# A change to a kernel

A Trainium2 kernel in raw Bass for eight cores. Each change is traced through the code before it is run; then its result is given, and at the end why.

## The inputs

From the reference program:

~~~python
kernel_name = 'mk_prb_d1_jaxref_2048_a9c745'
~~~

The reference program's inputs, by name, type and shape, before any split over the cores:

~~~text
L0_attn_x: float32 [2, 8192, 2048]
L0_attn_Wq: float32 [2048, 2048]
L0_attn_bq: float32 [2048]
L0_attn_Wk: float32 [2048, 512]
L0_attn_bk: float32 [512]
L0_attn_Wv: float32 [2048, 512]
L0_attn_bv: float32 [512]
L0_attn_Wo: float32 [2048, 2048]
L0_attn_bo: float32 [2048]
L0_ffn_wq_gate: int32 [5632, 2048]
L0_ffn_s_gate: float32 [5632]
L0_ffn_wq_up: int32 [5632, 2048]
L0_ffn_s_up: float32 [5632]
L0_ffn_wq_down: int32 [2048, 5632]
L0_ffn_s_down: float32 [2048]
~~~

## The kernel

This version passes the check below. Parts that the changes do not touch are left out, as marked.

~~~python
import collections
import contextlib
import math
import numpy as np
import concourse.bass as bass
import concourse.mybir as mybir
from concourse.bass_utils import run_bass_kernel_spmd
F32 = mybir.dt.float32
BF16 = mybir.dt.bfloat16
U8 = mybir.dt.uint8
AF = mybir.ActivationFunctionType
ALU = mybir.AluOpType
AX = mybir.AxisListType
T = 8192
D = 2048
OWN = 2048
NCH = 16
NHT = 44
NSLOT = 5
EXPS = 1.0 / math.sqrt(128.0)
LN_EPS = 1e-5
UNITS = [(s, h) for s in range(4) for h in range(16)]
PAIRS = [(u, p) for u, (s, _) in enumerate(UNITS) for p in range(8 * (s + 1))]
PAIR_NO = {up: i for i, up in enumerate(PAIRS)}
RING = [(s, g, j) for s in range(4) for g in range(4) for j in range(s + 1)]
RING_NO = {c: n for n, c in enumerate(RING)}
JOB_MM = {"T": 8, "K": 16, "V": 16, "KN": 4, "CK": 1, "Q": 16, "QN": 4, "CQ": 1, "AT": 4, "WO": 16}
JOB_COST = {"T": 2.5, "K": 16, "V": 16, "KN": 4, "CK": 1, "Q": 16, "QN": 4, "CQ": 1, "AT": 1.2, "WO": 16}
# ... lines 29 to 75 left out
def schedule():
# ... lines 77 to 79 left out
    at = [0]
    pending = collections.deque()
    done = set()
    def small(job):
        seq.append(("J", job, 0, JOB_MM[job[0]]))
        done.add(job)
        return JOB_COST[job[0]]
# ... lines 87 to 93 left out
        m0 = at[0]
        m1 = min(16, m0 + max(1, n), inside[0][0] if inside else 16)
        seq.append(("J", job, m0, m1))
        at[0] = m1
# ... lines 98 to 102 left out
    def flush(job, i):
        while job not in done:
            step_job(16, i)
    def left_to(mark):
        total = 0.0
        for n, (job, inside) in enumerate(bg):
            total += (16 - (at[0] if n == 0 else 0)) * cost[job]
            total += sum(JOB_COST[j[0]] for _, j in inside)
            if job == mark:
                return total
        return 0.0
    def blocked(units_done):
        if not bg:
            return True
        job = bg[0][0]
        return job[0] == "Q" and job[1] > 0 and (job[1] - 1) * 16 + job[2] >= units_done
# ... lines 119 to 126 left out
    for i, (u, p) in enumerate(PAIRS):
# ... lines 128 to 132 left out
        per = max(0.0, left_to(marker[s]) - extra * (15 - h)) / steps
# ... lines 134 to 140 left out
        if i + 2 < len(PAIRS):
            s2, h2 = UNITS[PAIRS[i + 2][0]]
            if PAIRS[i + 2][1] == 0 and h2 % 4 == 0:
                flush(("CQ", s2, h2 // 4), i)
            seq.append(("S", i + 2))
        seq.append(("AV", i))
        if p == npairs - 1:
            units_done += 1
            pending.append((i + 3, u))
    while bg:
        step_job(16, len(PAIRS) + 9)
    seq.append(("F",))
    while pending:
        small(("AT", pending.popleft()[1], 0))
    for o in range(16):
        seq.append(("J", ("WO", o, 3), 0, 16))
    return seq
SEQ = schedule()
JOB_NO = {}
JOB_BANK = {}
BANK_JOBS = ([], [])
_bank, _open = 0, False
for _it in SEQ:
    if _it[0] != "J":
        continue
    _job, _m0, _m1 = _it[1:]
    if JOB_MM[_job[0]] == 16:
        if _m0 == 0:
            _bank = 1 - _bank
        _open = _m1 < 16
    if _m0 == 0:
        if JOB_MM[_job[0]] == 16:
            _b = _bank
        elif _open:
# ... lines 175 to 178 left out
        JOB_BANK[_job] = (_b, len(BANK_JOBS[_b]))
        BANK_JOBS[_b].append(_job)
SEQ_END = {it[1]: x for x, it in enumerate(SEQ) if it[0] == "J" and it[3] == JOB_MM[it[1][0]]}
SEQ_AV = {it[1]: x for x, it in enumerate(SEQ) if it[0] == "AV"}
WO_LIST = [j for j in JOB_NO if j[0] == "WO"]
WO_NO = {j: n for n, j in enumerate(WO_LIST)}
ROPE_LIST = [j for j in sorted(SEQ_END, key=SEQ_END.get) if j[0] in ("K", "Q")]
ROPE_NO = {j: n for n, j in enumerate(ROPE_LIST)}
WOW_NO = {(o, 0): o for o in range(16)}
WOW_NO.update({(o, 1): 16 + o for o in range(16)})
def wow_buf(k):
    if k < 16:
        return k % 2, k // 2
    b = (k - 14) % 4
    return b, (k - 16) // 4
def ring_last_pair(n):
    s, g, j = RING[n]
    return PAIR_NO[(16 * s + 4 * g + 3, 8 * j + 7)]
def ring_trigger():
    at = {}
    for n, (s, g, j) in enumerate(RING):
        x = SEQ_END[("K", 4 * j + 3, 3)]
        if n >= NSLOT:
            x = max(x, SEQ_AV[ring_last_pair(n - NSLOT)])
        at.setdefault(x, []).append(n)
    return at
RING_AT = ring_trigger()
def build_program():
    nc = bass.Bass("TRN2", target_bir_lowering=False)
    x_in = nc.dram_tensor("x_perm", [T, D], F32, kind="ExternalInput").ap()
    x_own = nc.dram_tensor("x_ownT", [16, 128, OWN], F32, kind="ExternalInput").ap()
    wq = nc.dram_tensor("wq_t", [128, 16, 2048], F32, kind="ExternalInput").ap()
    wk = nc.dram_tensor("wk_t", [128, 8192], F32, kind="ExternalInput").ap()
    wv = nc.dram_tensor("wv_t", [128, 8192], F32, kind="ExternalInput").ap()
    wo = nc.dram_tensor("wo_t", [128, 16, 2048], F32, kind="ExternalInput").ap()
    cst_in = nc.dram_tensor("cst", [128, 148], F32, kind="ExternalInput").ap()
    wg_d = nc.dram_tensor("wg8", [128, 44, 2048], U8, kind="ExternalInput").ap()
    wu_d = nc.dram_tensor("wu8", [128, 44, 2048], U8, kind="ExternalInput").ap()
    wd_d = nc.dram_tensor("wd8", [128, 16, 44 * 128], U8, kind="ExternalInput").ap()
    ktab_in = nc.dram_tensor("ktab", [16, 128, 1024], F32, kind="ExternalInput").ap()
    qtab_in = nc.dram_tensor("qtab", [4, 128, 1024], F32, kind="ExternalInput").ap()
    idm_in = nc.dram_tensor("idm", [128, 256], F32, kind="ExternalInput").ap()
    out = nc.dram_tensor("out", [16, 128, OWN], F32, kind="ExternalOutput").ap()
    kt_scr = nc.dram_tensor("kt_scr", [4, 128, T], BF16, kind="Internal").ap()
    v_scr = nc.dram_tensor("v_scr", [4, 128, 64, 129], BF16, kind="Internal").ap()
    xo_scr = nc.dram_tensor("xo_scr", [16, 128, OWN], BF16, kind="Internal").ap()
    ft_scr = nc.dram_tensor("ft_scr", [16, 128, OWN], BF16, kind="Internal").ap()
    acc_scr = nc.dram_tensor("acc_scr", [16, 128, OWN], F32, kind="Internal").ap()
    wq_scr = nc.dram_tensor("wq_scr", [128, 16, 2048], BF16, kind="Internal").ap()
    wo_scr = nc.dram_tensor("wo_scr", [128, 16, 2048], BF16, kind="Internal").ap()
    xo_pv = xo_scr.rearrange("a p c -> p a c")
    ft_pv = ft_scr.rearrange("a p c -> p a c")
    def at(name, off, shape, dt):
        return nc.alloc_sbuf_tensor_at(name, shape, dt, offset=off).ap()
    top = [16896]
    def take(name, shape, dt):
        size = int(np.prod(shape[1:])) * {F32: 4, BF16: 2, U8: 1}[dt]
        ap = at(name, top[0], shape, dt)
        top[0] += (size + 31) & ~31
        return ap
    R1 = top[0]
    wkb = take("wkb", [128, 8192], BF16)
# ... lines 241 to 245 left out
    R2 = top[0]
    xoT = take("xoT", [128, 16, 512], BF16)
    wqb = [take(f"wqb{i}", [128, 2048], BF16) for i in range(2)]
    xnb = [take(f"xnb{i}", [128, D], BF16) for i in range(2)]
    R3 = top[0]
    kring = [take(f"kring{i}", [128, 2048], BF16) for i in range(NSLOT)]
    vring = [take(f"vring{i}", [128, 16, 129], BF16) for i in range(NSLOT)]
    qt = take("qt", [128, 16 * 512], BF16)
    ptb = [take(f"ptb{i}", [128, 2, 512], BF16) for i in range(4)]
# ... lines 255 to 262 left out
    R3_END = top[0]
    assert R2 - R1 == 90112 and R3 - R2 == 32768
    QT = R3 + NSLOT * (4096 + 4128)
    cst = take("cst_s", [128, 148], F32)
# ... lines 267 to 285 left out
    lnv = take("lnv", [128, 1], F32)
    eps_c = take("eps_c", [128, 1], F32)
    cb_c = take("cb_c", [128, 1], F32)
    ccol = take("ccol", [128, 16], F32)
    assert top[0] <= 229376, top[0]
    xe = [at(f"xe{i}", R3 + 8192 * i, [128, D], F32) for i in range(4)]
    idm_f = at("idm_f", R3 + 32768, [128, 256], F32)
    WST = [QT, QT + 8192, QT + 16384, R2, R2 + 8192, R2 + 16384, QT, QT + 8192]
    wst = [at(f"wst{i}", WST[i], [128, 2048], F32) for i in range(8)]
    xbuf = [xb[0], xb[1]] + xe + [xb[j % 2] for j in range(6, 64)]
    feat = [at(f"feat{i}", R1 + 16384 * i, [128, 16, 512], BF16) for i in range(4)]
    ost = [at(f"ost{i}", R1 + 65536 + 2048 * i, [128, 512], F32) for i in range(3)]
    WOB = [R1 + 71680, R1 + 75776, R3, R3 + 4096 * NSLOT]
    wob = [at(f"wob{i}", WOB[i], [128, 2048], BF16) for i in range(4)]
    xt = [at(f"xt{i}", R1 + 81920 + 2048 * i, [128, 512], F32) for i in range(3)]
    gu = at("gu", R1, [128, NHT, 1024], BF16)
    xnf = at("xnf", R2, [128, 16, 1024], BF16)
    FW = [QT, R3 + 4096]
    wg8 = [at(f"wg8_{i}", FW[i], [128, 2048], U8) for i in range(2)]
    wu8 = [at(f"wu8_{i}", FW[i] + 2048, [128, 2048], U8) for i in range(2)]
    wgb = [at(f"wgb{i}", FW[i] + 4096, [128, 2048], BF16) for i in range(2)]
    wub = [at(f"wub{i}", FW[i] + 8192, [128, 2048], BF16) for i in range(2)]
    fgo = [at(f"fgo{i}", R3 + 24608 + 2048 * i, [128, 512], F32) for i in range(4)]
    wd8 = [at("wd8_0", R3 + 32800, [128, 44 * 128], U8), at("wd8_1", R3 + 16384, [128, 44 * 128], U8)]
    wdb = [at(f"wdb{i}", QT + 12288 + 11264 * i, [128, 44 * 128], BF16) for i in range(2)]
    acc = [at(f"acc{i}", R3 + 2048 * i, [128, 512], F32) for i in range(2)]
    dst = [at("dst0", R3 + 22016, [128, 512], F32), at("dst1", R3 + 38432, [128, 512], F32)]
    assert R3 + 40480 <= QT and QT + 12288 + 2 * 11264 <= R3_END
    P = nc.alloc_psum_tensor("P", [128, 4096], F32).ap()
    BK = [P[:, 512 * i: 512 * (i + 1)] for i in range(8)]
    BKH = [b.bitcast(BF16) for b in BK]
    SB = [P[:, 1024 * i: 1024 * (i + 1)].rearrange("p (t c) -> p t c", t=2) for i in range(2)]
    AVQ = P[:, 2048:2048 + 684].rearrange("p (a c) -> p a c", a=4)
    with contextlib.ExitStack() as stack:
        def sem(name):
            return stack.enter_context(nc.semaphore(name))
        s_id = sem("ident_ld")
        s_const = sem("const_ld")
        s_prep = sem("const_ready")
        s_vones = sem("v_ones")
        s_wst = [sem(f"wkv_ld{i}") for i in range(6)]
        s_wkv = sem("wkv_cast")
        s_x_ld = [sem(f"x_ld{i}") for i in range(2)]
        s_xe_ld = [sem(f"xe_ld{i}") for i in range(4)]
        s_ktab = sem("ktab_ld")
        s_qtab = sem("qtab_ld")
        s_wq_ld = [sem(f"wq_ld{i}") for i in range(2)]
        s_wqb_ld = [sem(f"wq_bf_ld{i}") for i in range(2)]
        s_wob_ld = [sem(f"wo_bf_ld{i}") for i in range(4)]
        s_wqst = [sem(f"wq_st{i}") for i in range(2)]
        s_wost = [sem(f"wo_st{i}") for i in range(2)]
        s_ring = [sem(f"ring_ld{i}") for i in range(NSLOT)]
        s_var = sem("variance")
        s_lnv = sem("ln_variance")
        s_rstd = sem("rstd")
        s_xn = sem("xn")
        s_seq = sem("vector_order")
        s_bgmm = [sem(f"bg_mm{i}") for i in range(2)]
        s_bgev = [sem(f"bg_free{i}") for i in range(2)]
        s_rope = sem("roped")
        s_ksq = sem("k_squares")
        s_qsq = sem("q_squares")
# ... lines 348 to 352 left out
        s_cc = sem("c_ready")
        s_own = sem("own_copied")
        s_kst = [sem(f"k_st{i}") for i in range(2)]
        s_vst = [sem(f"v_st{i}") for i in range(2)]
        s_vst0 = [sem(f"v_st_first{i}") for i in range(2)]
        s_xost = sem("own_st")
        s_s = sem("scores")
        s_p = sem("p_ready")
        s_m = sem("p_masked")
        s_av = sem("av_pair")
        s_att = sem("att_ready")
        s_fst = [sem(f"feat_st{i}") for i in range(2)]
        s_feat = [sem(f"feat_ld{i}") for i in range(3)]
        s_wo_ld = [sem(f"wo_ld{i}") for i in range(2)]
        s_xt = [sem(f"xt_ld{i}") for i in range(3)]
        s_ost = [sem(f"acc_st{i}") for i in range(3)]
# ... lines 369 to 383 left out
        def bank_of(job):
            return 6 + JOB_BANK[job][0]
        def job_done(e, job):
            b, k = JOB_BANK[job]
            e.wait_ge(s_bgmm[b], k + 1)
        def roped(e, *job):
            e.wait_ge(s_rope, ROPE_NO[job] + 1)
        def job_evicted(e, *jobs):
            for b in range(2):
                n = max([JOB_BANK[j][1] + 1 for j in jobs if JOB_BANK[j][0] == b], default=0)
                if n:
                    e.wait_ge(s_bgev[b], n)
        def store_v(e, a, b):
            job_evicted(e, ("V", a, b))
            e.dma_start(out=v_scr[:, :, 4 * a + b, :].rearrange("g p c -> p g c"),
                        in_=vst[b % 2][:, :, :]).then_inc((s_vst if a else s_vst0)[b % 2], 16)
        def v_buffer_free(e, a, b):
            n = 4 * a + b
            if 2 <= n < 6:
                e.wait_ge(s_vst0[b % 2], 16 * (n // 2))
            elif n >= 6:
                e.wait_ge(s_vst[b % 2], 16 * ((n - 4) // 2))
        def x_loaded(e, j):
            if 2 <= j < 6:
                e.wait_ge(s_xe_ld[j - 2], 16)
            else:
                e.wait_ge(s_x_ld[j % 2], 16 if j < 2 else 16 * ((j - 6) // 2 + 2))
        def kv_stored(e, g, r):
            e.wait_ge(s_kst[g % 2], 16 * (2 * r + g // 2 + 1))
            for i in range(2):
                e.wait_ge(s_vst0[i], 32)
                if r:
                    e.wait_ge(s_vst[i], 32 * r)
        def on_scalar(job):
            return (job[0] == "V" and job[1] < 4) or (job[0] == "T" and job[1] < 16 and job[2] == 1)
        LAST_JOBS = sorted(JOB_NO, key=JOB_NO.get)[-2:]
        NPAIR = len(PAIRS)
        EARLY = PAIR_NO[(59, 31)]
        def sync_program(e):
            def load_wo(k):
                b, o = wow_buf(k)[0], k % 16
                e.wait_ge(s_wost[o % 2], 16 * (o // 2 + 1))
                e.dma_start(out=wob[b][:], in_=wo_scr[:, o]).then_inc(s_wob_ld[b], 16)
            def store_out(m, tc):
                c0 = m // 16 * 1024 + tc * 512
                e.wait_ge(s_dev, 2 * m + tc + 1)
                e.dma_start(out=out[m % 16][:, c0:c0 + 512], in_=dst[tc][:]
                            ).then_inc(s_out[tc], 16)
            e.dma_start(out=xb[0][:], in_=x_in[0:128, :]).then_inc(s_x_ld[0], 16)
            e.dma_start(out=idm_f[:], in_=idm_in[:, :]).then_inc(s_id, 16)
            def load_wkv(i):
                src = wv if i < 4 else wk
                e.dma_start(out=wst[i][:], in_=src[:, 2048 * (i % 4):2048 * (i % 4 + 1)]
                            ).then_inc(s_wst[i % 6], 16)
            def load_x(j):
                e.dma_start(out=xbuf[j][:], in_=x_in[128 * j:128 * (j + 1), :]).then_inc(
                    s_xe_ld[j - 2] if 2 <= j < 6 else s_x_ld[j % 2], 16)
# ... lines 441 to 453 left out
            for j in range(6, 8):
                e.wait_ge(s_xn, j - 5)
                load_x(j)
            e.dma_start(out=qtab[:], in_=qtab_in[0]).then_inc(s_qtab, 16)
            for x, it in enumerate(SEQ):
                if it[0] == "J":
                    job, m0, m1 = it[1:]
                    kind, a, b = job
                    if m1 == JOB_MM["T"] and kind == "T" and b == 0 and 8 <= a + 3 < 64:
                        e.wait_ge(s_xn, a + 2)
                        e.dma_start(out=xb[(a + 1) % 2][:],
                                    in_=x_in[(a + 3) * 128:(a + 4) * 128, :]
                                    ).then_inc(s_x_ld[(a + 1) % 2], 16)
                    if m0 == 0 and kind == "Q" and a == 0:
                        e.wait_ge(s_wq_ld[b % 2], 16 * (b // 2 + 1))
                        e.dma_start(out=wq_scr[:, b], in_=wqb[b % 2][:]).then_inc(s_wqst[b % 2], 16)
                    if m0 == 0 and kind == "WO" and b == 0:
                        e.wait_ge(s_wo_ld[a % 2], 16 * (a // 2 + 1))
                        e.dma_start(out=wo_scr[:, a], in_=wob[a % 2][:]).then_inc(s_wost[a % 2], 16)
                    if m0 == 0 and kind == "WO":
                        w = WO_NO[job]
                        for v in range(3) if w == 0 else [w + 2] if w + 2 < 64 else []:
                            if v >= 3:
                                job_evicted(e, WO_LIST[v - 3])
                            elif v == 2:
                                roped(e, "Q", 3, 15)
                            else:
                                roped(e, "K", 15, 3)
                            o, st = WO_LIST[v][1:]
                            e.dma_start(out=xt[v % 3][:], in_=x_own[o][:, st * 512:(st + 1) * 512]
                                        ).then_inc(s_xt[v % 3], 16)
                    if m1 == JOB_MM[kind] and kind == "Q" and 16 <= 16 * a + b + 2 < 64:
                        n = 16 * a + b + 2
                        e.wait_ge(s_wqst[n % 2], 128)
                        job_done(e, job)
                        e.dma_start(out=wqb[n % 2][:], in_=wq_scr[:, n % 16]
                                    ).then_inc(s_wqb_ld[n % 2], 16)
                    if m1 == JOB_MM[kind] and kind == "WO" and (b == 3 or (b == 2 and a >= 14)):
                        k = a + (20 if b == 3 else 4)
                        if k < 32:
                            job_done(e, job)
                            load_wo(k)
                    if m1 == JOB_MM[kind]:
                        if kind == "K":
                            n = 4 * a + b
                            roped(e, "K", a, b)
                            e.dma_start(out=kt_scr[b][:, a * 512:(a + 1) * 512],
                                        in_=ktst[n % 2][:]).then_inc(s_kst[n % 2], 16)
                            if b == 3 and a + 1 < NCH:
                                e.dma_start(out=ktab[:], in_=ktab_in[a + 1]).then_inc(s_ktab, 16)
                        elif kind == "V":
                            if a:
                                store_v(e, a, b)
                        elif kind == "KN" and a % 4 == 3:
                            s = a // 4
                            roped(e, "K", a, 3)
                            e.wait_ge(s_own, a + 1)
                            e.dma_start(out=xo_pv[:, :, s * 512:(s + 1) * 512],
                                        in_=xoT[:, :, :]).then_inc(s_xost, 16)
                            if s == 3:
                                for i in range(2):
                                    e.wait_ge(s_fst[0], 128 * (i + 1))
                                    e.wait_ge(s_fst[1], 128 * (i + 1))
                                    e.dma_start(out=feat[i][:, :, :],
                                                in_=ft_pv[:, :, i * 512:(i + 1) * 512]
                                                ).then_inc(s_feat[i], 16)
                        elif kind == "Q" and b == 15:
                            if a < 3:
                                roped(e, "Q", a, 15)
                                e.dma_start(out=qtab[:], in_=qtab_in[a + 1]).then_inc(s_qtab, 16)
                            else:
                                job_done(e, job)
                                e.wait_ge(s_xost, 64)
                                e.dma_start(out=xnf[:, :, :], in_=xo_pv[:, :, 0:1024]
                                            ).then_inc(s_xnf, 16)
                        elif kind == "AT" and a < 48:
                            job_evicted(e, job)
                            s, h = UNITS[a]
                            e.dma_start(out=ft_scr[h][:, s * 512:(s + 1) * 512],
                                        in_=fstg[a % 2][:]).then_inc(s_fst[a % 2], 16)
                            if a == 47:
                                e.wait_ge(s_fst[0], 384)
                                e.wait_ge(s_fst[1], 384)
                                job_done(e, ("K", 15, 3))
                                e.dma_start(out=feat[2][:, :, :], in_=ft_pv[:, :, 1024:1536]
                                            ).then_inc(s_feat[2], 16)
                        elif kind == "WO":
                            w = WO_NO[job]
                            job_evicted(e, job)
                            e.dma_start(out=acc_scr[a][:, b * 512:(b + 1) * 512],
                                        in_=ost[w % 3][:]).then_inc(s_ost[w % 3], 16)
                if it == ("AV", EARLY):
                    e.wait_ge(s_av, EARLY + 1)
                    load_wo(16)
# ... lines 548 to 551 left out
                    e.wait_ge(s_av, NPAIR)
                    e.dma_start(out=wg8[1][:], in_=wg_d[:, 1]).then_inc(s_g_ld[1], 16)
                    e.dma_start(out=wu8[1][:], in_=wu_d[:, 1]).then_inc(s_u_ld[1], 16)
                for n in RING_AT.get(x, ()):
                    s, g, j = RING[n]
                    if n >= NSLOT:
                        e.wait_ge(s_av, ring_last_pair(n - NSLOT) + 1)
                    else:
                        e.wait_ge(s_prep, 2)
                    kv_stored(e, g, 4 * j + 3)
                    e.dma_start(out=kring[n % NSLOT][:],
                                in_=kt_scr[g][:, j * 2048:(j + 1) * 2048]
                                ).then_inc(s_ring[n % NSLOT], 16)
                    e.dma_start(out=vring[n % NSLOT][:, :, :],
                                in_=v_scr[g][:, 16 * j:16 * j + 16, :]
                                ).then_inc(s_ring[n % NSLOT], 16)
            for F in range(2):
                if F:
                    e.wait_ge(s_u, 88)
                    e.dma_start(out=xnf[:, :, :], in_=xo_pv[:, :, 1024:2048]
                                ).then_inc(s_xnf, 16)
                for ht in range(NHT):
# ... lines 574 to 600 left out
            e.wait_ge(s_out[1], 512)
        def gpsimd_program(e):
            for i in range(2):
                e.memset(vst[i][:, :, 128:129], 1.0).then_inc(s_vones, 1)
            masked = 0
            def load_wo(k):
                b = wow_buf(k)[0]
                e.dma_start(out=wob[b][:], in_=wo[:, k % 16]).then_inc(s_wo_ld[b], 16)
            for x, it in enumerate(SEQ):
                if it[0] == "S":
                    i = it[1]
                    u, p = PAIRS[i]
                    s, h = UNITS[u]
                    em = 2 * p - 16 * s
                    if em >= 0:
                        if em % 4 == 2:
                            if i >= 4:
                                e.wait_ge(s_av, i - 3)
                            e.memset(ptb[i % 4][:, :, 128 * (em // 4):32 * em], 0.0)
                        e.wait_ge(s_p, i + 1)
                        if masked == 0:
                            e.wait_ge(s_prep, 2)
                        masked += 1
                        e.tensor_tensor(out=ptb[i % 4][:, :, 32 * em:32 * em + 64],
                                        in0=ptb[i % 4][:, :, 32 * em:32 * em + 64],
                                        in1=maskb[:, :, :], op=ALU.mult).then_inc(s_m, 1)
                elif it[0] == "J" and it[3] == JOB_MM[it[1][0]]:
                    kind, a, b = it[1]
                    if kind == "V" and a == 0:
                        store_v(e, a, b)
                    elif kind == "K" and b == 3:
                        if a == 0:
                            e.wait_ge(s_wkv, 8)
                            e.dma_start(out=wqb[0][:], in_=wq[:, 0]).then_inc(s_wq_ld[0], 16)
                            e.dma_start(out=wqb[1][:], in_=wq[:, 1]).then_inc(s_wq_ld[1], 16)
                        job_evicted(e, *[("T", 4 * a + t, hf) for t in range(4) for hf in range(2)])
                        if a % 4 == 0 and a:
                            job_done(e, ("Q", a // 4 - 1, 15))
                            e.wait_ge(s_xost, 16 * (a // 4))
                        e.tensor_copy(
                            out=xoT[:, :, (a % 4) * 128:(a % 4 + 1) * 128].rearrange(
                                "p a (t c) -> p a t c", t=4),
                            in_=xnT[a % 2].rearrange("p a (t c) -> p a t c", t=4)[:, :, :, 0:32]
                        ).then_inc(s_own, 1)
                    elif kind == "Q":
                        q = 16 * a + b
                        if q + 2 < 16:
                            job_done(e, it[1])
                            e.wait_ge(s_wqst[q % 2], 16 * (q // 2 + 1))
                            e.dma_start(out=wqb[q % 2][:], in_=wq[:, q + 2]
                                        ).then_inc(s_wq_ld[q % 2], 16)
                        if q == 48:
                            e.wait_ge(s_xn, 64)
                            load_wo(0)
                            load_wo(1)
                    elif kind == "CQ":
                        e.wait_ge(s_crt, 4 * a + b + 1)
                        if a:
                            e.wait_ge(s_p, PAIR_NO[(16 * (a - 1) + 4 * b + 3, 8 * a - 1)] + 1)
                        e.tensor_scalar(out=ccol[:, 4 * b:4 * b + 4], in0=croot[:], scalar1=-1.0,
                                        scalar2=None, op0=ALU.mult).then_inc(s_cc, 1)
                    elif kind == "WO" and b == 2 and a + 2 < 16:
                        job_done(e, it[1])
                        e.wait_ge(s_wost[a % 2], 16 * (a // 2 + 1))
                        load_wo(a + 2)
        def vector_program(e):
            count = [0]
            def mark(ins):
                count[0] += 1
                ins.then_inc(s_seq, 1)
            def settle(e):
                e.wait_ge(s_seq, count[0])
# ... lines 673 to 680 left out
            def ln_stats(j):
                i = j % 2
                x_loaded(e, j)
                for k in range(4):
                    st = e.bn_stats(out=stats[i][:, k, :], in_=xbuf[j][:, 512 * k:512 * (k + 1)])
                mark(st)
                settle(e)
                e.bn_aggr(out=mv[i][:], in_=stats[i].rearrange("p a c -> p (a c)")
                          ).then_inc(s_var, 1)
            def ln_norm(j):
                i = j % 2
                e.wait_ge(s_rstd, j + 1)
                if j >= 2:
                    job_done(e, ("T", j - 2, 1))
                e.tensor_scalar(out=xnb[i][:], in0=xbuf[j][:], scalar1=mv[i][:, 0:1],
                                scalar2=rstd[i][:], op0=ALU.subtract,
                                op1=ALU.mult).then_inc(s_xn, 1)
            def cast_gate_up(n):
                pp = n % 2
                e.wait_ge(s_g_ld[pp], 16 * (n // 2 + 1))
                if n >= 2:
                    e.wait_ge(s_u, 2 * (n - 1))
                e.tensor_scalar(out=wgb[pp][:], in0=wg8[pp][:], scalar1=-128.0, scalar2=None,
                                op0=ALU.add).then_inc(s_gc, 1)
                e.wait_ge(s_u_ld[pp], 16 * (n // 2 + 1))
                e.tensor_scalar(out=wub[pp][:], in0=wu8[pp][:], scalar1=-128.0, scalar2=None,
                                op0=ALU.add).then_inc(s_uc, 1)
            def cast_down(m):
                e.wait_ge(s_d_ld[m % 2], 16 * (m // 2 + 1))
                if m >= 2:
                    e.wait_ge(s_dm, 2 * (m - 1))
                e.tensor_scalar(out=wdb[m % 2][:], in0=wd8[m % 2][:], scalar1=-128.0,
                                scalar2=None, op0=ALU.add).then_inc(s_dc, 1)
# ... lines 714 to 756 left out
            for x, it in enumerate(SEQ):
# ... lines 758 to 785 left out
                if kind == "T":
                    j, r = a, a // 4
                    if not on_scalar(job):
                        if r >= 2 and j % 4 == 0 and b == 0:
                            job_done(e, ("K", r - 2, 3))
                            e.wait_ge(s_own, r - 1)
                        job_done(e, job)
                        e.tensor_copy(out=xnT[r % 2][:, 8 * b:8 * b + 8,
# ... lines 794 to 848 left out
                elif kind == "AT":
# ... lines 850 to 853 left out
                    if a >= 48:
                        if a == 48:
                            job_done(e, ("K", 15, 3))
                            e.wait_ge(s_own, 16)
                        dest = feat[3][:, a - 48, :]
                    else:
                        if a >= 2:
                            e.wait_ge(s_fst[a % 2], 16 * (a // 2))
                        dest = fstg[a % 2][:]
                    e.tensor_scalar(out=dest, in0=BKH[bank][:, 0:512], scalar1=bvs[:, g:g + 1],
# ... lines 864 to 909 left out
        def scalar_program(e):
            def root(j):
                e.wait_ge(s_var, j + 1)
                e.activation(out=lnv[:], in_=mv[j % 2][:, 1:2], func=AF.Ln, bias=eps_c[:]
                             ).then_inc(s_lnv, 1)
                e.wait_ge(s_lnv, j + 1)
                e.activation(out=rstd[j % 2][:], in_=lnv[:], func=AF.Exp, scale=-0.5
                             ).then_inc(s_rstd, 1)
            def cast_wkv(i):
                e.wait_ge(s_wst[i % 6], 16 * (i // 6 + 1))
                dest = wvb if i < 4 else wkb
                e.activation(out=dest[:, 2048 * (i % 4):2048 * (i % 4 + 1)], in_=wst[i][:],
                             func=AF.Identity).then_inc(s_wkv, 1)
            root(0)
            cast_wkv(0)
            for x, it in enumerate(SEQ):
# ... lines 926 to 949 left out
                elif it[0] == "J" and it[3] == JOB_MM[it[1][0]]:
# ... lines 951 to 963 left out
                    elif kind == "T" and on_scalar(job):
                        r = a // 4
                        if r >= 2 and a % 4 == 0:
                            job_done(e, ("K", r - 2, 3))
                            e.wait_ge(s_own, r - 1)
                        job_done(e, job)
                        e.activation(out=xnT[r % 2][:, 8 * b:8 * b + 8,
# ... lines 971 to 997 left out
        def tensor_program(e):
# ... lines 999 to 1028 left out
            for x, it in enumerate(SEQ):
                if it[0] == "S":
# ... lines 1031 to 1037 left out
                    if p % 8 == 0 and h % 4 == 0:
                        e.wait_ge(s_ring[n % NSLOT], 32 * (n // NSLOT + 1))
                    if i >= 2:
                        e.wait_ge(s_p, i - 1)
                    for t in range(2):
                        kt = (2 * p + t) % 16
                        mm = e.matmul(out=SB[i % 2][:, t, c0:512],
                                      lhsT=kring[n % NSLOT][:, kt * 128:(kt + 1) * 128],
                                      rhs=qt[:, h * 512 + c0:(h + 1) * 512], start=True, stop=True)
                    mm.then_inc(s_s, 1)
                elif it[0] == "AV":
                    i = it[1]
                    u, p = PAIRS[i]
                    s, h = UNITS[u]
                    em = 2 * p - 16 * s
                    n = RING_NO[(s, h // 4, p // 8)]
                    if p == 0 and u:
                        e.wait_ge(s_att, u)
# ... lines 1056 to 1060 left out
                    for t in range(2):
                        kt = (2 * p + t) % 16
                        for qi in range(max(em, 0) // 4, 4):
                            mm = e.matmul(out=AVQ[:, qi, 0:129],
                                          lhsT=ptb[i % 4][:, t, qi * 128:(qi + 1) * 128],
                                          rhs=vring[n % NSLOT][:, kt, :],
                                          start=(p == 0 and t == 0 and qi in (0, 3)),
                                          stop=(em + t == 4 * qi + 3), skip_group_check=True)
# ... lines 1069 to 1072 left out
                else:
                    job, m0, m1 = it[1:]
                    kind, a, b = job
                    bank = bank_of(job)
                    which, k = JOB_BANK[job]
                    if m0 == 0 and k:
                        job_evicted(e, BANK_JOBS[which][k - 1])
                    if m0 == 0:
                        if kind == "T" and b == 0:
                            e.wait_ge(s_xn, a + 1)
                        elif kind == "V":
                            job_evicted(e, ("T", 4 * a + b, 0), ("T", 4 * a + b, 1))
                        elif kind == "K" and b == 0:
                            job_evicted(e, *[("T", 4 * a + t, hf)
                                             for t in range(4) for hf in range(2)])
                        elif kind == "KN":
                            e.wait_ge(s_ksq, 4 * (a + 1))
                        elif kind == "CK":
                            e.wait_ge(s_dgk, 4 * a + 4)
                        elif kind == "Q":
                            q = 16 * a + b
                            if a == 0:
                                e.wait_ge(s_wq_ld[b % 2], 16 * (b // 2 + 1))
                            else:
                                e.wait_ge(s_wqb_ld[b % 2], 16 * ((q - 16) // 2 + 1))
                            if b == 0:
                                e.wait_ge(s_own, 4 * (a + 1))
                        elif kind == "QN":
                            e.wait_ge(s_qsq, 16 * a + 4 * b + 4)
                        elif kind == "CQ":
                            e.wait_ge(s_dgq, 4 * a + b + 1)
                        elif kind == "AT":
                            e.wait_ge(s_att, a + 1)
                        elif kind == "WO":
                            wb, use = wow_buf(WOW_NO[(a, 0 if b < 3 else 1)])
                            if b < 3:
                                e.wait_ge(s_wo_ld[wb], 16 * (use + 1))
                            else:
                                e.wait_ge(s_wob_ld[wb], 16 * (use + 1))
                            if a == 0 and b < 3:
                                e.wait_ge(s_feat[b], 16)
                            if a == 0 and b == 3:
                                job_evicted(e, *[("AT", u, 0) for u in range(48, 64)])
                    for m in range(m0, m1):
                        first, last = m == 0, m == JOB_MM[kind] - 1
                        if kind == "T":
                            dt = 8 * b + m
# ... lines 1120 to 1127 left out
                        elif kind == "V":
                            if a == 0 and m % 4 == 0:
                                e.wait_ge(s_wkv, 1 + m // 4)
                            mm = e.matmul(out=BK[bank], lhsT=xnT[a % 2][:, m, b * 128:(b + 1) * 128],
                                          rhs=wvb[:, 512 * m:512 * (m + 1)], start=first, stop=last)
                        elif kind in ("KN", "QN"):
                            mm = e.matmul(out=P[0:4, 512 * bank:512 * (bank + 1)],
                                          lhsT=onehot[:, m, :], rhs=sqb[m][:],
                                          start=first, stop=last)
                        elif kind == "CK":
                            mm = e.matmul(out=BK[bank][:, 0:4], lhsT=ones4[:], rhs=dgk[:],
                                          start=True, stop=True)
                        elif kind == "CQ":
                            mm = e.matmul(out=BK[bank][:, 0:4], lhsT=ones4[:], rhs=dgq[:],
                                          start=True, stop=True)
                        elif kind == "Q":
                            mm = e.matmul(out=BK[bank],
                                          lhsT=wqb[b % 2][:, m * 128:(m + 1) * 128],
                                          rhs=xoT[:, m, :], start=first, stop=last)
                        elif kind == "AT":
                            mm = e.transpose(out=BKH[bank][:, m * 128:(m + 1) * 128],
                                             in_=attb[a % 2][:, m * 128:(m + 1) * 128],
                                             identity=ident_bf[:])
                        else:
                            wb = wow_buf(WOW_NO[(a, 0 if b < 3 else 1)])[0]
                            mm = e.matmul(out=BK[bank],
                                          lhsT=wob[wb][:, m * 128:(m + 1) * 128],
                                          rhs=feat[b][:, m, :], start=first, stop=last)
                    if m1 == JOB_MM[kind]:
                        mm.then_inc(s_bgmm[which], 1)
            for F in range(2):
# ... lines 1159 to 1185 left out
        blk.tensor(tensor_program)
    return nc
_ROPE_BASE = 1000000.0
def _rope_tables(positions):
    inv = 1.0 / _ROPE_BASE ** (np.arange(0, 64, dtype=np.float64) * 2.0 / 128.0)
    ang = inv[:, None] * np.asarray(positions, dtype=np.float64)[None, :]
    cos, sin = np.cos(ang), np.sin(ang)
    return np.concatenate([np.concatenate([cos, cos], axis=0),
                           np.concatenate([sin, -sin], axis=0)], axis=1).astype(np.float32)
def host_inmaps(L0_attn_x, L0_attn_Wq, L0_attn_bq, L0_attn_Wk, L0_attn_bk,
# ... lines 1196 to 1198 left out
    x = np.asarray(L0_attn_x, dtype=np.float32)
    wq = np.asarray(L0_attn_Wq, dtype=np.float32)
    wk = np.asarray(L0_attn_Wk, dtype=np.float32)
    wv = np.asarray(L0_attn_Wv, dtype=np.float32)
# ... lines 1203 to 1213 left out
    def tiled(w):
        return np.ascontiguousarray(
            w.reshape(16, 128, 16, 128).transpose(1, 2, 0, 3)).reshape(128, 16, 2048)
# ... lines 1217 to 1250 left out
def kernel(**inputs):
    in_maps = host_inmaps(**inputs)
    nc = build_program()
    res = run_bass_kernel_spmd(nc, in_maps, core_ids=list(range(8)))
    full = np.empty((2, T, D), dtype=np.float32)
    for cid in range(8):
        b, c = cid // 4, cid % 4
        full[b, c::4] = np.asarray(res.results[cid]["out"]).reshape(D, OWN).T
    return full
# ... lines 1260 to 1263 left out
~~~

## The check

Each version is built for the chip and then run in the instruction-level simulator with its race detector on. The run must end, and the outputs must be finite and agree with the reference within bounds. A version can fail by a data race, a semaphore race, a deadlock, NaN or inf, wrong values, a read of memory that it has not written, or a refusal by the build. The simulator fills memory that was never written with NaN and refuses most reads of bytes that still belong to an earlier tile.

## Change 1, to the kernel above

~~~diff
--- before.py
+++ after.py
@@ -194,13 +194,33 @@
 def ring_last_pair(n):
     s, g, j = RING[n]
     return PAIR_NO[(16 * s + 4 * g + 3, 8 * j + 7)]
+def seq_columns():
+    total, at = 0, []
+    for it in SEQ:
+        at.append(total)
+        if it[0] == "S":
+            total += 1024
+        elif it[0] == "AV":
+            total += 1032
+        elif it[0] == "J":
+            total += (it[3] - it[2]) * (512 if JOB_MM[it[1][0]] == 16 else 128)
+    return at
+SEQ_COLS = seq_columns()
+RING_AHEAD = 81920
 def ring_trigger():
     at = {}
+    first_use = {RING_NO[(s, h // 4, p // 8)]: i for i, (u, p) in reversed(list(enumerate(PAIRS)))
+                 for s, h in [UNITS[u]]}
+    seq_s = {it[1]: x for x, it in enumerate(SEQ) if it[0] == "S"}
     for n, (s, g, j) in enumerate(RING):
         x = SEQ_END[("K", 4 * j + 3, 3)]
         if n >= NSLOT:
             x = max(x, SEQ_AV[ring_last_pair(n - NSLOT)])
+        need = seq_s[first_use[n]]
+        while SEQ_COLS[x + 1] < SEQ_COLS[need] - RING_AHEAD:
+            x += 1
         at.setdefault(x, []).append(n)
+    assert all(x > SEQ_END[("Q", 0, 15)] for x, ns in at.items() if NSLOT - 1 in ns)
     return at
 RING_AT = ring_trigger()
 def build_program():
@@ -292,6 +312,8 @@
     idm_f = at("idm_f", R3 + 32768, [128, 256], F32)
     WST = [QT, QT + 8192, QT + 16384, R2, R2 + 8192, R2 + 16384, QT, QT + 8192]
     wst = [at(f"wst{i}", WST[i], [128, 2048], F32) for i in range(8)]
+    wq0 = [wqb[0], wqb[1], at("wq0_2", R3 + 4096 * (NSLOT - 1), [128, 2048], BF16),
+           at("wq0_3", R3 + 4096 * NSLOT + 4128 * (NSLOT - 1), [128, 2048], BF16)]
     xbuf = [xb[0], xb[1]] + xe + [xb[j % 2] for j in range(6, 64)]
     feat = [at(f"feat{i}", R1 + 16384 * i, [128, 16, 512], BF16) for i in range(4)]
     ost = [at(f"ost{i}", R1 + 65536 + 2048 * i, [128, 512], F32) for i in range(3)]
@@ -329,10 +351,10 @@
         s_xe_ld = [sem(f"xe_ld{i}") for i in range(4)]
         s_ktab = sem("ktab_ld")
         s_qtab = sem("qtab_ld")
-        s_wq_ld = [sem(f"wq_ld{i}") for i in range(2)]
+        s_wq_ld = [sem(f"wq_ld{i}") for i in range(4)]
         s_wqb_ld = [sem(f"wq_bf_ld{i}") for i in range(2)]
         s_wob_ld = [sem(f"wo_bf_ld{i}") for i in range(4)]
-        s_wqst = [sem(f"wq_st{i}") for i in range(2)]
+        s_wqst = [sem(f"wq_st{i}") for i in range(4)]
         s_wost = [sem(f"wo_st{i}") for i in range(2)]
         s_ring = [sem(f"ring_ld{i}") for i in range(NSLOT)]
         s_var = sem("variance")
@@ -422,7 +444,11 @@
         def sync_program(e):
             def load_wo(k):
                 b, o = wow_buf(k)[0], k % 16
-                e.wait_ge(s_wost[o % 2], 16 * (o // 2 + 1))
+                if k < 18:
+                    e.wait_ge(s_wost[o % 2], 16 * (o // 2 + 1))
+                else:
+                    e.wait_ge(s_wost[0], 128)
+                    e.wait_ge(s_wost[1], 128)
                 e.dma_start(out=wob[b][:], in_=wo_scr[:, o]).then_inc(s_wob_ld[b], 16)
             def store_out(m, tc):
                 c0 = m // 16 * 1024 + tc * 512
@@ -464,12 +490,6 @@
                         e.dma_start(out=xb[(a + 1) % 2][:],
                                     in_=x_in[(a + 3) * 128:(a + 4) * 128, :]
                                     ).then_inc(s_x_ld[(a + 1) % 2], 16)
-                    if m0 == 0 and kind == "Q" and a == 0:
-                        e.wait_ge(s_wq_ld[b % 2], 16 * (b // 2 + 1))
-                        e.dma_start(out=wq_scr[:, b], in_=wqb[b % 2][:]).then_inc(s_wqst[b % 2], 16)
-                    if m0 == 0 and kind == "WO" and b == 0:
-                        e.wait_ge(s_wo_ld[a % 2], 16 * (a // 2 + 1))
-                        e.dma_start(out=wo_scr[:, a], in_=wob[a % 2][:]).then_inc(s_wost[a % 2], 16)
                     if m0 == 0 and kind == "WO":
                         w = WO_NO[job]
                         for v in range(3) if w == 0 else [w + 2] if w + 2 < 64 else []:
@@ -484,7 +504,9 @@
                                         ).then_inc(s_xt[v % 3], 16)
                     if m1 == JOB_MM[kind] and kind == "Q" and 16 <= 16 * a + b + 2 < 64:
                         n = 16 * a + b + 2
-                        e.wait_ge(s_wqst[n % 2], 128)
+                        if n < 18:
+                            for i in range(4):
+                                e.wait_ge(s_wqst[i], 64)
                         job_done(e, job)
                         e.dma_start(out=wqb[n % 2][:], in_=wq_scr[:, n % 16]
                                     ).then_inc(s_wqb_ld[n % 2], 16)
@@ -504,19 +526,14 @@
                         elif kind == "V":
                             if a:
                                 store_v(e, a, b)
-                        elif kind == "KN" and a % 4 == 3:
-                            s = a // 4
-                            roped(e, "K", a, 3)
-                            e.wait_ge(s_own, a + 1)
-                            e.dma_start(out=xo_pv[:, :, s * 512:(s + 1) * 512],
-                                        in_=xoT[:, :, :]).then_inc(s_xost, 16)
-                            if s == 3:
-                                for i in range(2):
-                                    e.wait_ge(s_fst[0], 128 * (i + 1))
-                                    e.wait_ge(s_fst[1], 128 * (i + 1))
-                                    e.dma_start(out=feat[i][:, :, :],
-                                                in_=ft_pv[:, :, i * 512:(i + 1) * 512]
-                                                ).then_inc(s_feat[i], 16)
+                        elif kind == "Q" and a == 3 and b in (2, 5):
+                            i = b // 3
+                            job_evicted(e, ("KN", 15, 0))
+                            e.wait_ge(s_own, 16)
+                            e.wait_ge(s_fst[0], 128 * (i + 1))
+                            e.wait_ge(s_fst[1], 128 * (i + 1))
+                            e.dma_start(out=feat[i][:, :, :], in_=ft_pv[:, :, i * 512:(i + 1) * 512]
+                                        ).then_inc(s_feat[i], 16)
                         elif kind == "Q" and b == 15:
                             if a < 3:
                                 roped(e, "Q", a, 15)
@@ -558,6 +575,10 @@
                         e.wait_ge(s_av, ring_last_pair(n - NSLOT) + 1)
                     else:
                         e.wait_ge(s_prep, 2)
+                    if n == NSLOT - 1:
+                        job_done(e, ("Q", 0, 15))
+                        e.wait_ge(s_wqst[2], 64)
+                        e.wait_ge(s_wqst[3], 64)
                     kv_stored(e, g, 4 * j + 3)
                     e.dma_start(out=kring[n % NSLOT][:],
                                 in_=kt_scr[g][:, j * 2048:(j + 1) * 2048]
@@ -607,6 +628,14 @@
                 b = wow_buf(k)[0]
                 e.dma_start(out=wob[b][:], in_=wo[:, k % 16]).then_inc(s_wo_ld[b], 16)
             for x, it in enumerate(SEQ):
+                if it[0] == "J" and it[2] == 0:
+                    kind, a, b = it[1]
+                    if kind == "Q" and a == 0:
+                        e.wait_ge(s_wq_ld[b % 4], 16 * (b // 4 + 1))
+                        e.dma_start(out=wq_scr[:, b], in_=wq0[b % 4][:]).then_inc(s_wqst[b % 4], 16)
+                    elif kind == "WO" and b == 0:
+                        e.wait_ge(s_wo_ld[a % 2], 16 * (a // 2 + 1))
+                        e.dma_start(out=wo_scr[:, a], in_=wob[a % 2][:]).then_inc(s_wost[a % 2], 16)
                 if it[0] == "S":
                     i = it[1]
                     u, p = PAIRS[i]
@@ -628,6 +657,15 @@
                     kind, a, b = it[1]
                     if kind == "V" and a == 0:
                         store_v(e, a, b)
+                    elif kind == "V" and a == 1 and b == 1:
+                        e.wait_ge(s_xn, 5)
+                        e.dma_start(out=wq0[2][:], in_=wq[:, 2]).then_inc(s_wq_ld[2], 16)
+                        e.dma_start(out=wq0[3][:], in_=wq[:, 3]).then_inc(s_wq_ld[3], 16)
+                    elif kind == "KN" and a % 4 == 3:
+                        s = a // 4
+                        e.wait_ge(s_own, a + 1)
+                        e.dma_start(out=xo_pv[:, :, s * 512:(s + 1) * 512],
+                                    in_=xoT[:, :, :]).then_inc(s_xost, 16)
                     elif kind == "K" and b == 3:
                         if a == 0:
                             e.wait_ge(s_wkv, 8)
@@ -644,11 +682,11 @@
                         ).then_inc(s_own, 1)
                     elif kind == "Q":
                         q = 16 * a + b
-                        if q + 2 < 16:
+                        if q + 4 < 16:
                             job_done(e, it[1])
-                            e.wait_ge(s_wqst[q % 2], 16 * (q // 2 + 1))
-                            e.dma_start(out=wqb[q % 2][:], in_=wq[:, q + 2]
-                                        ).then_inc(s_wq_ld[q % 2], 16)
+                            e.wait_ge(s_wqst[q % 4], 16 * (q // 4 + 1))
+                            e.dma_start(out=wq0[q % 4][:], in_=wq[:, q + 4]
+                                        ).then_inc(s_wq_ld[q % 4], 16)
                         if q == 48:
                             e.wait_ge(s_xn, 64)
                             load_wo(0)
@@ -1092,7 +1130,7 @@
                         elif kind == "Q":
                             q = 16 * a + b
                             if a == 0:
-                                e.wait_ge(s_wq_ld[b % 2], 16 * (b // 2 + 1))
+                                e.wait_ge(s_wq_ld[b % 4], 16 * (b // 4 + 1))
                             else:
                                 e.wait_ge(s_wqb_ld[b % 2], 16 * ((q - 16) // 2 + 1))
                             if b == 0:
@@ -1142,7 +1180,7 @@
                                           start=True, stop=True)
                         elif kind == "Q":
                             mm = e.matmul(out=BK[bank],
-                                          lhsT=wqb[b % 2][:, m * 128:(m + 1) * 128],
+                                          lhsT=(wqb[b % 2] if a else wq0[b % 4])[:, m * 128:(m + 1) * 128],
                                           rhs=xoT[:, m, :], start=first, stop=last)
                         elif kind == "AT":
                             mm = e.transpose(out=BKH[bank][:, m * 128:(m + 1) * 128],
~~~

### Trace

1. Hunks in order.
- `seq_columns`, `RING_AHEAD`, `ring_trigger`: move the SEQ index of each K/V ring load later, and add an assert for ring 4.
- `wq0`: four buffers, two of them new aliases over `kring[4]` and `vring[4]`.
- `s_wq_ld`, `s_wqst`: 2 to 4 entries each.
- Sync `load_wo`: `s_wost` thresholds change for k >= 18.
- The stores to `wq_scr`, `wo_scr` and `xo_scr` move from sync to gpsimd.
- The `wqb` reload waits on `s_wqst` only for n < 18, on four semaphores.
- The `feat[0..1]` loads move from KN(15) to Q(3,2) and Q(3,5).
- Ring 4 gains waits. gpsimd loads `wq[2]` and `wq[3]` at V(1,1), then q+4.
- Tensor Q(0,b) reads `wq0[b%4]`.

2. Addresses. `kring` is 4096 B per slot and `vring` is 16*129*2 = 4128 B. `wq0_2` is R3+16384..20480, exactly `kring[4]`. `wq0_3` is R3+36992..41088, inside `vring[4]`, which ends at QT = R3+41120. Early aliases: `xe[2]` covers R3+16384..24576 and holds x tile 4. `xe[3]` ends at R3+32768, `idm_f` at R3+33792, and `wst[0]` begins at QT. Only `xe[2]` overlaps.

3. Is tile 4 consumed before `wq[2]` lands? gpsimd does `e.wait_ge(s_xn, 5)`. `ln_norm(4)` gives the fifth increment and follows `ln_stats(4)` on the vector queue. That wait orders the write. It cannot hang: tile 4 was loaded by sync long before, and T(4) itself needs the same count.

4. Slots of Wq, by hand. b=0 and 1 are loaded at K(0,3), b=2 and 3 at V(1,1). Q(0,0) waits `s_wq_ld[0]` >= 16, and its store raises `s_wqst[0]` to 16. After job_done and that count, `wq[4]` goes to slot 0 and Q(0,4) waits 32. The middle trip q=7 refills slot 3 with 11 after `s_wqst[3]` >= 32. The last trip is q=11, which refills slot 3 with 15, and Q(0,15) waits 64. Each slot ends with four loads and four stores, 64. Each increment follows a wait for the previous one, so no two in flight share a count.

5. Reload of `wqb`. n=16 is at the end of Q(0,14), and sync waits all four `s_wqst` >= 64. `wqb[0]` was last read by Q(0,12) and its store, both covered. n=17 follows Q(0,15), and `wqb[1]` was last used by Q(0,13). Later n need no `s_wqst` wait, since sync already passed 64 for every row of `wq_scr`.

6. Does that wait close a cycle? `s_wqst[3]` reaches 64 only when gpsimd gets to the start of Q(0,15), while sync stands at Q(0,14)'s end. If S items lie between them, gpsimd waits on `s_p`, which needs ring loads from sync. A cycle needs a ring whose trigger and first use both lie in that gap. For s=0 the trigger is bounded by K(3,3) and otherwise sits at least about 81920 columns before the use. It is not pushed past the need. One Q job is 8192 columns and one S/AV pair 2056, so tens of pairs would have to stand between two adjacent Q jobs. An AT chain through `s_fst` would also need several units (8 pairs each) there. `step_job` and `schedule` are partly left out, so the exact gap is not visible, but the pacing formula spreads the work left to a marker over 128 pairs and gives a few pairs per Q job. No cycle is shown.

7. `ring_trigger` code. The `first_use` comprehension runs reversed, so the smallest i wins. Its keys (s, h//4, p//8) all exist in RING. `x + 1` stays at or below `need`, so it is in range. The walk only raises x, so the slot-free bound stays. The assert concerns ring 4, first used at S(128). CQ(0,3) is flushed before S(96), and 81920 columns before S(128) is about 15 pairs if some 5500 columns go per pair with background work. Even at 2056 per pair plus jobs, a considerable background load keeps it under 32 pairs. The left-out schedule decides the exact figure; the printed lines make the assert plausible.

8. Ring 4 over the Wq slots: sync waits job_done Q(0,15), `s_wqst[2]` and `s_wqst[3]` >= 64. The tensor engine completes matmuls in program order, as the Trainium skill's TensorE page states, so Q(0,14)'s reads of `wq0_2` are done too. The stores out of both are complete. Tensor's first ring-4 read waits `s_ring[4]` >= 32, both DMAs.

9. `xo_scr`. gpsimd copies into `xoT` at K(a,3), then at KN(a) waits `s_own` >= a+1 and issues the DMA. The next overwrite, at a=4, waits `s_xost` >= 16; at a=8 it waits 32, at a=12 48. Sync reads `xo_scr` only after `s_xost` >= 64. The removed `roped` wait guarded nothing in `xoT`.

10. `feat[0..1]` cover R1..R1+32768, starting with `wkb`; the next names are left out. Sync waits KN(15) evicted and `s_own` 16, and has already passed `roped(K,15,3)` for the K store and the V(15) evictions for its V stores. Those are no weaker than the former waits. Do the `s_fst` thresholds 128 and 256 wait on sync's own future stores? Q(3,2) is blocked until more than 34 units are done and Q(3,5) until more than 37, so AT(15) and AT(31) lie behind. `feat[2]` at AT(47) lost the KN(15) `s_own` wait, but Q(3,2) precedes CQ(3,0), which is flushed before S of unit 48, ahead of AT(47). The new wait takes its place.

11. Wo. gpsimd stores `wob[a%2]` at WO(a,0)'s start after `s_wo_ld`; WO(a,2)'s end waits `s_wost` before the refill. Sync k=16 and 17 need 16 each, from WO(0,0) and WO(1,0). k=18 is at WO(14,2)'s end and waits `s_wost[1]` >= 128, which needs WO(15,0)'s store. Could gpsimd be held by sync before it? WO(15,0) is the next big job. Its load came at WO(13,2). `xt` for w=44 and w=45 was issued at w=42 and w=43. Ring (3,3,3) is triggered near pair (59,23), with more than 30 pairs to its use. A masked S in so small a gap depends on no later sync item. At k=18 `wob[0]` is free: WO(14,2) done and all stores counted. At k=19 the same holds for `wob[1]` after WO(15,2).

12. Operands are legal: the new lhsT slices are bf16 SBUF [128,128], the DMAs with a cast from F32 to BF16 stay on gpsimd, and the plain stores moved there are allowed. Four more semaphores leave the printed list below the 256 on the core, of which some are reserved.

13. Weighing: no certain fault is found. The riskiest new access is the `wq[2]` load into `kring[4]` and its later reuse by ring 4, closed by `e.wait_ge(s_xn, 5)` and by `job_done(e, ("Q", 0, 15))` with the `s_wqst` waits. The residual risk is a cycle at the early `s_wqst[3]` wait, or the assert, both resting on the unseen schedule. The forecast is a pass.

Verdict before the run: it passes the check (chance of passing: 84 in 100).

### Result

The version passed the check. It also gave the right result on a Trainium2 chip.

## Why change 1 passed

A near version failed with a data race:

~~~text
RaceCondition: Single-core race (core 0)
WRITE(wob0_135) without proper synchronization with prior op READ(wob0_135) that updates wo_st0 to 128, but this WRITE only waited on wo_st0 >= 112. Both are SDMA packets (numbered per (queue, engine) ring, over the whole run, in the order their producers registered them): prior is packets on SWDGE queue 0 (qPoolDynamic) engines 0,1,2,3,4,5,6,7,8,9,10,11,12,13,14,15 (#70 on engine 0); current is packets on HWDGE queue of SP (qSPDynamicHW) engines 0,1,2,3,4,5,6,7,8,9,10,11,12,13,14,15 (#493 on engine 0): different DMA queues, and nothing but a waited semaphore orders packets across queues. Reme [cut]
[cut]
~~~

From that version to this one:

~~~diff
--- before.py
+++ after.py
@@ -445,5 +445,9 @@
             def load_wo(k):
                 b, o = wow_buf(k)[0], k % 16
-                e.wait_ge(s_wost[o % 2], 16 * (o // 2 + 1))
+                if k < 18:
+                    e.wait_ge(s_wost[o % 2], 16 * (o // 2 + 1))
+                else:
+                    e.wait_ge(s_wost[0], 128)
+                    e.wait_ge(s_wost[1], 128)
                 e.dma_start(out=wob[b][:], in_=wo_scr[:, o]).then_inc(s_wob_ld[b], 16)
             def store_out(m, tc):
~~~

The easiest place to break is the refill of `wob[0]` by `load_wo(18)`. Sync issues it after `("WO", 14, 2)`, when row 14's store to `wo_scr` may still be reading `wob[0]`. That is the eighth even row's store, so it raises `s_wost[0]` to 128.

The near version waits `16 * (o // 2 + 1)` with o = 2, only 32. The message credits 112. That likely arrives indirectly: gpsimd waits 112 after `("WO", 12, 2)` before loading row 14, and sync's `job_done` depends on that load. Nothing covers the step from 112 to 128, so READ(wob0) and WRITE(wob0) are unordered.

In the kernel before the change, sync issued both the store and the refill on the SP queue. The Trainium skill's DMA page says that within one queue of one engine an earlier descriptor has finished reading when a later one completes. Moving the store to gpsimd removes that cover. The message states the deciding rule: across queues "nothing but a waited semaphore orders packets".

For k >= 18 the passing version waits 128 on both `s_wost` entries, so all sixteen stores are done before `wob[0]` or `wob[1]` is refilled. k = 16 and 17 fill `wob[2]` and `wob[3]`, which no store reads.

The trace in hindsight. Step 11 decided it: "At k=18 `wob[0]` is free", with all stores counted and `wob[1]` following at k=19. It did not say that the old threshold of 32 would race once the store left sync's queue, and step 13 ranked the `wq[2]` load as riskier. Steps 6 and 7 rested on the left-out `schedule` and `step_job`; the spread "over 128 pairs" and "some 5500 columns" per pair are guesses. So is step 11's trigger "near pair (59,23)", since the new walk may move that ring load later. The pass settles that the assert holds and that the `s_wqst[3]` and `s_wost[1]` waits close no cycle in this schedule.

To carry over. When a DMA that reads a buffer moves to another issuing queue, recheck every later DMA from a different queue that overwrites that buffer: the waits its issuing engine has passed by then, directly or through another engine, must cover the last such read, not merely the DRAM row it fetches.
